# Decoder layer: causal self-attention, cross-attention and ternary-weight feed-forward

A Trainium2 kernel in raw Bass, and a series of changes to it. Each change is traced through the code, then its result is given.

Each batch's self-attention and cross-attention is cut into four head-group units, and every engine walks the same `PLAN` of events, acting on those that concern it. Queries and keys are split into three parts that together keep fp32 precision, written to DRAM scratch, and loaded as stacks into `qst` and `kst`. TensorE forms scores twice: once in `score` for the row maxima, and once in `ring`, which ScalarE exponentiates into `prob`; the value products of a pair of units gather in `oacc`. The feed-forward part quantizes its weights to ternary values on VectorE, using the mean magnitude from `wsum`. Counting semaphores order the engines, some with thresholds numbered from `PLAN` (`misc_read`, `ring_ready`, `s_read` and others), some with fixed counts (`wq_step`).

## The inputs

The reference program's inputs, by name, type and shape:

~~~text
x: float32 [4, 512, 128]
ctx_1024: float32 [4, 77, 128]
L0_attn_qkv_w: float32 [128, 384]
L0_attn_qkv_b: float32 [384]
L0_attn_proj_w: float32 [128, 128]
L0_attn_proj_b: float32 [128]
L0_xattn_Wq: float32 [128, 128]
L0_xattn_bq: float32 [128]
L0_xattn_Wk: float32 [128, 128]
L0_xattn_bk: float32 [128]
L0_xattn_Wv: float32 [128, 128]
L0_xattn_bv: float32 [128]
L0_xattn_Wo: float32 [128, 128]
L0_xattn_bo: float32 [128]
L0_ffn_w1: float32 [512, 128]
L0_ffn_b1: float32 [512]
L0_ffn_w2: float32 [128, 512]
L0_ffn_b2: float32 [128]
~~~

## The kernel

This version passes the check below. Parts that the changes do not touch are left out, as marked.

~~~python
from contextlib import ExitStack
import numpy as np
import concourse.bass as bass
from concourse import mybir
ALU = mybir.AluOpType
ACT = mybir.ActivationFunctionType
AX = mybir.AxisListType
F32 = mybir.dt.float32
BF16 = mybir.dt.bfloat16
P = 128
B, T, C = 4, 512, 128
NT = T // P
H, D = 16, 8
HU = 4
NU = H // HU
NB = 3
FEAT = 512
LCTX = 77
EPS = 1e-5
WARM = 10
MASKED = -3.0e38
ROUND = 12582912.0
QSCALE = 1.0 / float(np.sqrt(np.float32(D)))
QPART = (0, 0, 0, 1, 1, 2)
KPART = (0, 1, 2, 0, 1, 0)
RUNS = {QPART: ((0, 0, 3), (1, 0, 2), (2, 0, 1)), KPART: ((0, 1, 3), (0, 1, 2), (0, 1, 1))}
NBLK = len(QPART) + 1
MROW = len(QPART) * D
NSTACK = 5
NV = 4
BEFORE = {
    "self": {"stats": -3.95, "norm": -3.75, "turn": -3.45, "q": -3.15, "k": -2.8, "v": -2.45, "write": -2.05},
    "cross": {"stats": -3.95, "norm": -3.75, "turn": -3.45, "q": -3.15, "write": -2.75},
}
OF_UNIT = {"load": -1.8, "score": 0.5, "msplit": 1.0, "mturn": 1.45, "vslot": 1.8, "prob": 2.12, "value": 3.1,
           "spread": 0.8, "oout": 3.95}
AFTER = {"oturn": 3.3, "oturn 1": 4.15, "aturn": 4.45, "oproj": 4.75, "fstats": 5.1, "fscale": 5.3, "frows": 5.6,
         "fturn": 6.0, "fup": 6.3, "fup 1": 6.3, "fnorm": 7.3, "fquant": 7.6, "fquant 1": 7.8, "fhturn": 8.1,
         "fhturn 1": 8.4, "fdown": 8.7, "fdown 1": 9.0, "fstore": 9.0}
SCHUNKS = {
    "self": [(3, j, 1, 512) for j in range(HU)] + [(2, j, 1, 384) for j in range(HU)]
            + [(1, 0, 2, 256), (1, 2, 2, 256), (0, 0, 4, 128)],
    "cross": [(i, 0, 4, LCTX) for i in range(NT)],
}
PCHUNKS = {
    "self": [[(0, 0, 0), (1, 0, 512)], [(2, 0, 0), (3, 0, 512)],
             [(0, 3, 0), (0, 1, 128), (1, 3, 512), (1, 1, 640)],
             [(2, 3, 0), (2, 1, 128), (3, 3, 512), (3, 1, 640)],
             [(0, 2, 0), (1, 2, 256), (2, 2, 512), (3, 2, 768)]],
    "cross": [[(0, 0, 0), (1, 0, 512)], [(2, 0, 0), (3, 0, 512)]],
}
PROJ = {"self": ("q", "k", "v"), "cross": ("q",)}
def _units():
    def batch(kind, b, pairs=(0, 1)):
        return [(kind, b, 2 * p + e) for p in pairs for e in range(2)]
    return (batch("self", 0) + batch("self", 1) + batch("self", 2)
            + batch("cross", 0, (0,)) + batch("self", 3, (0,)) + batch("cross", 0, (1,)) + batch("self", 3, (1,))
            + batch("cross", 1) + batch("cross", 2) + batch("cross", 3))
UNITS = _units()
FIRST = {(k, b): UNITS.index((k, b, 0)) for k, b, _ in UNITS}
LAST = {(k, b): UNITS.index((k, b, NU - 1)) for k, b, _ in UNITS}
def _plan():
    marks = []
    def at(when, *events):
        marks.extend((when, e) for e in events)
    for (kind, b), u0 in FIRST.items():
        if (kind, b) != ("self", 0):
            for what in ("stats", "norm", "turn") + PROJ[kind] + ("write",):
                at(u0 + BEFORE[kind][what], (what, kind, b))
    for u, (kind, b, g) in enumerate(UNITS):
        if u >= NU:
            at(u + OF_UNIT["load"], ("load", u))
        n = len(SCHUNKS[kind])
        for c in range(n):
            at(u + (c + OF_UNIT["score"]) / n, ("score", u, c))
        for what in ("msplit", "mturn", "vslot"):
            at(u + OF_UNIT[what], (what, u))
        n = len(PCHUNKS[kind])
        for c in range(n):
            at(u + OF_UNIT["prob"] + c / n, ("prob", u, c))
        n = NT if kind == "self" else 1
        for kt in range(n):
            at(u + OF_UNIT["value"] + OF_UNIT["spread"] * kt / n, ("value", u, kt))
        if u % 2:
            at(u + OF_UNIT["oout"], ("oout", u))
    for (kind, b), u1 in LAST.items():
        for what in ("oturn", "oturn 1", "aturn", "oproj"):
            at(u1 + AFTER[what], (what[:5], kind, b) + ((int(what[-1] == "1"),) if what[:5] == "oturn" else ()))
        if kind == "cross":
            for what in ("fstats", "fscale", "frows", "fturn", "fup", "fnorm", "fquant", "fhturn", "fdown", "fstore"):
                if what in ("fup", "fquant", "fhturn", "fdown"):
                    at(u1 + AFTER[what], (what, b, 0))
                    at(u1 + AFTER[what + " 1"], (what, b, 1))
                else:
# ... lines 95 to 98 left out
PLAN = _plan()
MISC_USES = ("turn", "q", "k", "v", "mturn", "oturn", "aturn", "oproj", "fturn", "fdown")
RING_USES = ("prob", "fup", "fhturn")
def number(events, names):
    return {e: n for n, e in enumerate([e for e in events if e[0] in names])}
FIRST_KEYS = ("k", "self", 0)
MISC = number(PLAN, MISC_USES)
RING = number(PLAN, RING_USES)
SCORE = number(PLAN, ("score",))
JOB = number(PLAN, ("stats",))
OPAND = number(PLAN, ("q", "k"))
LOADS = number(PLAN, ("load",))
OUTS = number(PLAN, ("aturn",))
MASKS = number([e for e in PLAN if e[0] == "prob" and UNITS[e[1]][0] == "self"], ("prob",))
def before(numbers, event, names):
    found = None
    for e in PLAN[:PLAN.index(event)]:
        if e[0] in names:
            found = e
    return found
def decoder(nc, x, ctx_t, w_qkv, b_qk, b_v, w_p, b_p, xw_q, xb_q, xw_k, xb_k, xw_v, xb_v, xw_o, xb_o,
            w1_t, b1, w2_t, b2, out):
    with ExitStack() as ctx:
        def sb(name, shape, dt=F32):
            return ctx.enter_context(nc.sbuf_tensor(name, shape, dt))
        def ps(name, shape, dt=F32):
            return ctx.enter_context(nc.psum_tensor(name, shape, dt))
        def sem(name):
            return ctx.enter_context(nc.semaphore(name))
# ... lines 128 to 198 left out
        scratch = nc.dram_tensor("scratch", [2, 2, NBLK, P, T], BF16, kind="Internal").ap()
        cscratch = nc.dram_tensor("cscratch", [NBLK, P, B * LCTX], BF16, kind="Internal").ap()
# ... lines 201 to 247 left out
        def tiles(b):
            return x_sb[:, NT * b:NT * b + NT, :]
        def misc_free(eng, event):
            if MISC[event] and event != FIRST_KEYS:
                eng.wait_ge(misc_read, MISC[event])
        def bank(event):
            return oacc if event == FIRST_KEYS else misc
        def misc_written(eng, event):
            eng.wait_ge(misc_ready, MISC[event] + 1)
        def ring_slot(event):
            return RING[event] % 2
        def ring_free(eng, event):
            if RING[event] >= 2:
                eng.wait_ge(ring_read[ring_slot(event)], RING[event] // 2)
        def ring_written(eng, event):
            eng.wait_ge(ring_ready, RING[event] + 1)
        def ring_used(eng, event):
            eng.wait_ge(ring_read[ring_slot(event)], RING[event] // 2 + 1)
        def loads_of(u):
            return 16 * sum(2 if UNITS[v][0] == "self" else 1 for v in range(u % NSTACK, u + 1, NSTACK))
        def written_after(kind, b):
            n = 0
            for e in PLAN:
                if e[0] == "write":
                    n += 16 * 3 * (2 if e[1] == "self" else 1)
                    if e[1:] == (kind, b):
                        return n
        def earlier(event, names):
            return before(None, event, names)
        @block.sync
        def _(sp):
            xv = x.rearrange("b (i p) c -> b p i c", p=P)
            ov = out.rearrange("b (i p) c -> b p i c", p=P)
            sp.dma_start(tiles(0), xv[0]).then_inc(x_loaded[0], 16)
            sp.dma_start(bv_bc[:, :], b_v.to_broadcast([P, C])).then_inc(w_loaded, 16)
            sp.dma_start(bp_bc[:, :], b_p.to_broadcast([P, C])).then_inc(w_loaded, 16)
# ... lines 284 to 288 left out
            sp.dma_start(xbv_bc[:, :], xb_v.to_broadcast([P, C])).then_inc(c_loaded, 16)
            sp.dma_start(w1_sb[:, :], w1_t).then_inc(f_loaded, 16)
            sp.dma_start(w2_sb[:, :], w2_t).then_inc(f_loaded, 16)
            sp.dma_start(b1_bc[:, :], b1.to_broadcast([P, FEAT])).then_inc(f_loaded, 16)
            sp.dma_start(b2_bc[:, :], b2.to_broadcast([P, C])).then_inc(f_loaded, 16)
            sp.dma_start(wp_sb[:, :], w_p).then_inc(f_loaded, 16)
            sp.dma_start(xwq_sb[:, :], xw_q).then_inc(f_loaded, 16)
            sp.dma_start(xwo_sb[:, :], xw_o).then_inc(f_loaded, 16)
            sp.dma_start(xbo_bc[:, :], xb_o.to_broadcast([P, C])).then_inc(f_loaded, 16)
            sp.wait_ge(filled, 2)
            for n in range(2):
                for r in range(2):
                    sp.dma_start(scratch[r, n, NBLK - 1], filler[:, n, :]).then_inc(fill_written, 16)
            sp.dma_start(cscratch[NBLK - 1], filler[:, 1, 0:B * LCTX]).then_inc(fill_written, 16)
            for b in range(1, B):
                sp.dma_start(tiles(b), xv[b]).then_inc(x_loaded[b], 16)
            def write_rows(to, part, where, order):
                row = 0
                for first, step, blocks in RUNS[order]:
                    src = part[:, first:first + blocks, :] if step else \
                        part[:, first:first + 1, :].to_broadcast([P, blocks, part.shape[2]])
                    sp.dma_start(where[row:row + blocks].rearrange("r p t -> p r t"), src).then_inc(to, 16)
                    row += blocks
            def stack_source(where, g):
                return where[:, 32 * g:32 * g + 32, :].rearrange("r (d j) t -> r d (j t)", j=HU)
            def flat(stack):
                return stack[0:NBLK * D].rearrange("p j t -> p (j t)")
            def context_keys():
                sp.wait_ge(ctx_split, 4)
                write_rows(ctx_written, cparts, cscratch, KPART)
                sp.wait_ge(ctx_written, 48)
                sp.wait_ge(c_clear, 1)
                for g in range(NU):
                    sp.dma_start(flat(kcst[g]), stack_source(cscratch, g)).then_inc(ctx_stacked, 16)
            for event in PLAN:
                what = event[0]
                if what == "write":
                    _, kind, b = event
                    job = JOB[("stats", kind, b)]
                    if job >= 2:
                        old = [e for e, n in JOB.items() if n == job - 2][0]
                        for g in range(NU):
                            v = UNITS.index((old[1], old[2], g))
                            sp.wait_ge(stacked[v % NSTACK], loads_of(v))
                    for n, order in enumerate((QPART, KPART)[:2 if kind == "self" else 1]):
                        sp.wait_ge(split, OPAND[("qk"[n], kind, b)] + 1)
                        write_rows(written, parts[n], scratch[job % 2, n], order)
                elif what == "load":
# ... lines 337 to 342 left out
                    if u < NSTACK:
                        sp.wait_ge(q_clear, u + 1)
                        sp.wait_ge(k_clear, u + 1)
                    else:
                        v = u - NSTACK
                        sp.wait_ge(ring_ready, RING[("prob", v, len(PCHUNKS[UNITS[v][0]]) - 1)] + 1)
                    n = u % NSTACK
                    sp.dma_start(flat(qst[n]), stack_source(scratch[job % 2, 0], g)).then_inc(stacked[n], 16)
                    if kind == "self":
                        sp.dma_start(flat(kst[n]), stack_source(scratch[job % 2, 1], g)).then_inc(stacked[n], 16)
                    if u == NU - 1:
                        context_keys()
# ... lines 355 to 365 left out
        def _(pool):
            nc.gpsimd.memset(half[:, :], -0.5)
            nc.gpsimd.memset(ident[:, :], 0.0)
            nc.gpsimd.memset(maskb[:, :], 0.0)
            nc.gpsimd.memset(ones[:, :], 1.0).then_inc(const_a, 1)
            pool.wait_ge(const_a, 1)
            nc.gpsimd.affine_select(out=ident[:, :], in_=ident[:, :], compare_op=ALU.not_equal, fill=1.0, base=0,
# ... lines 373 to 375 left out
            pool.wait_ge(const_a, 3)
            nc.gpsimd.tensor_copy(identb[:, :], ident[:, :]).then_inc(const_b, 1)
            def clear_values():
                for n in range(NV):
                    nc.gpsimd.memset(vst[n][:, :, :, :], 0.0).then_inc(v_clear, 1)
                nc.gpsimd.memset(vctx[:, :, :, :], 0.0).then_inc(v_clear, 1)
                pool.wait_ge(v_clear, NV + 1)
                nc.gpsimd.memset(vctx[0:LCTX, :, :, D:D + 1], 1.0).then_inc(v_clear, 1)
                nc.gpsimd.memset(vcomp[:, :, :, :, D:D + 1], 1.0).then_inc(v_clear, 1)
                pool.wait_ge(v_clear, NV + 3)
            for event in PLAN:
                what = event[0]
                if what == "norm":
                    _, kind, b = event
                    job = JOB[("stats", kind, b)]
                    pool.wait_ge(stats, job + 1)
                    nc.gpsimd.tensor_scalar(nmean[:, :], mv[:, :, 0], -1.0, None, ALU.mult)
                    nc.gpsimd.tensor_scalar(var_eps[:, :], mv[:, :, 1], EPS, None, ALU.add).then_inc(rstd_steps, 1)
                    if job:
                        pool.wait_ge(xn_done, NT * job)
                    pool.wait_ge(rstd_steps, 3 * job + 1)
                    nc.gpsimd.tensor_tensor(rstd[:, :], var_eps[:, :], half[:, :], ALU.pow).then_inc(rstd_steps, 1)
                    pool.wait_ge(rstd_steps, 3 * job + 2)
                    nc.gpsimd.tensor_tensor(shift[:, :], nmean[:, :], rstd[:, :], ALU.mult).then_inc(rstd_steps, 1)
                    if job == 0:
                        for n in range(NSTACK):
# ... lines 402 to 405 left out
                elif what == "turn":
                    _, kind, b = event
                    job = JOB[("stats", kind, b)]
                    pool.wait_ge(xn_done, NT * (job + 1))
                    if kind == "cross" and b == 0:
                        pool.wait_ge(f_loaded, 128)
                    bias = bp_bc if kind == "self" else xbo_bc
                    nc.gpsimd.tensor_tensor(tiles(b), tiles(b), bias[:, :].unsqueeze(1).to_broadcast([P, NT, C]),
                                            ALU.add).then_inc(xb_done, 1)
                elif what in ("q", "k"):
                    n, o = int(what == "k"), OPAND[event]
                    pool.wait_ge(part1, o + 1)
                    nc.gpsimd.tensor_tensor(parts[n][:, 2, :], rest[n][:, :], parts[n][:, 1, :], ALU.subtract)\
                        .then_inc(split, 1)
                elif what == "vslot":
                    u = event[1]
                    kind, b, g = UNITS[u]
                    p, e = g // 2, g % 2
                    if u >= NV:
                        pool.wait_ge(pv, u - NV + 1)
                    if kind == "self":
                        misc_read_v = MISC[("v", kind, b)] + 1
                        pool.wait_ge(misc_read, misc_read_v)
                        src, dst = vcomp[:, b % 2, :, 8 * p:8 * p + 8, :], vst[u % NV][:, :, :, 16 * e:16 * e + D + 1]
# ... lines 430 to 434 left out
                elif what == "msplit":
                    u = event[1]
                    nm = nmax[:, u % 2]
                    pool.wait_ge(s_read, SCORE[("score", u, len(SCHUNKS[UNITS[u][0]]) - 1)] + 1)
                    if u >= 2:
                        misc_written(pool, ("mturn", u - 2))
                    if u:
                        pool.wait_ge(m_split, 4 * u)
                    nc.gpsimd.tensor_scalar(mparts[:, u % 2, 0], nm, 1.0, None, ALU.mult).then_inc(m_split, 1)
                    pool.wait_ge(m_split, 4 * u + 1)
                    nc.gpsimd.tensor_tensor(mrest[:, :, :], nm, mparts[:, u % 2, 0], ALU.subtract).then_inc(m_split, 1)
                    pool.wait_ge(m_split, 4 * u + 2)
                    nc.gpsimd.tensor_scalar(mparts[:, u % 2, 1], mrest[:, :, :], 1.0, None, ALU.mult).then_inc(m_split, 1)
                    pool.wait_ge(m_split, 4 * u + 3)
                    nc.gpsimd.tensor_tensor(mparts[:, u % 2, 2], mrest[:, :, :], mparts[:, u % 2, 1], ALU.subtract).then_inc(m_split, 1)
                elif what == "prob" and UNITS[event[1]][0] == "self":
                    _, u, c = event
# ... lines 452 to 461 left out
                elif what == "fscale":
# ... lines 463 to 467 left out
                    if b:
                        pool.wait_ge(f_rows, 5 * b)
                    nc.gpsimd.tensor_tensor(fvar[:, 1, :], fvar[:, 0, :], half[:, :], ALU.pow).then_inc(f_scale, 1)
                elif what == "frows":
                    b = event[1]
                    pool.wait_ge(f_cen, b + 1)
                    nc.gpsimd.tensor_tensor(tiles(b), tiles(b), b2_bc[:, :].unsqueeze(1).to_broadcast([P, NT, C]),
                                            ALU.add).then_inc(f_xb, 1)
                elif what == "fnorm":
                    b = event[1]
# ... lines 478 to 482 left out
        def _(act_e):
# ... lines 484 to 488 left out
            for event in PLAN:
# ... lines 490 to 528 left out
                elif what == "prob":
# ... lines 530 to 534 left out
                    n = ring_slot(event)
                    nc.scalar.activation(prob[u % 2][0:rows, c, :], ring[0:rows, n, :], ACT.Exp).then_inc(ring_read[n], 1)
                elif what == "oout":
                    u = event[1]
                    act_e.wait_ge(pv, u + 1)
                    old = [e for e in PLAN if e[0] == "oturn"]
                    if u // 2 >= 2:
                        kind, b, g = UNITS[u - 4]
                        misc_written(act_e, ("oturn", kind, b, g // 2))
                    nc.scalar.activation(o_sb[:, (u // 2) % 2, :], oacc[:, :], ACT.Copy).then_inc(o_out, 1)
                elif what == "aturn":
                    misc_written(act_e, event)
# ... lines 547 to 573 left out
        def _(pe):
            def context():
                pe.wait_ge(c_loaded, 96)
                nc.tensor.matmul(score[:, 0, 0:B * LCTX], xwk_sb[:, :], ctxT[:, :], start=True, stop=True)\
                    .then_inc(ctx_mm, 1)
                for b in range(B):
                    mm = nc.tensor.matmul(score[0:LCTX, 1, b * C:b * C + C], ctxT[:, b * LCTX:(b + 1) * LCTX],
                                          xwv_sb[:, :], start=True, stop=True)
                mm.then_inc(ctx_mm, 1)
                pe.wait_ge(wq_step, 2)
                nc.tensor.matmul(oacc[:, 0:2], ones[:, :], wsum[:, :], start=True, stop=True).then_inc(wq_mm, 1)
            def turned(rows, to, n):
                for i in range(n):
                    mm = nc.tensor.transpose(to[:, i * P:i * P + P], rows[:, i, :], ident[:, :])
                return mm
            pe.wait_ge(const_b, 3)
            pe.wait_ge(w_loaded, 64)
            for event in PLAN:
                what = event[0]
                if what in MISC_USES:
# ... lines 594 to 599 left out
                elif what == "q":
# ... lines 601 to 603 left out
                    w = wq_scaled[:, int(event[1] == "cross"), :]
                    nc.tensor.matmul(misc[:, :], w, xnT[:, :], start=True, stop=True).then_inc(misc_ready, 1)
                elif what == "k":
                    nc.tensor.matmul(bank(event)[:, :], wqkv_sb[:, C:2 * C], xnT[:, :], start=True, stop=True).then_inc(misc_ready, 1)
                elif what == "v":
                    for i in range(NT):
                        mm = nc.tensor.matmul(misc[:, i * C:i * C + C], xnT[:, i * P:i * P + P], wqkv_sb[:, 2 * C:3 * C],
                                              start=True, stop=True)
                    mm.then_inc(misc_ready, 1)
                    if event[2] == 0:
                        context()
                elif what == "score":
                    _, u, c = event
                    kind, b, g = UNITS[u]
                    i, j0, nj, keys = SCHUNKS[kind][c]
                    n, slot = SCORE[event], u % NSTACK
                    if u == 0 and c == 0:
                        pe.wait_ge(filled, 1)
                        for _ in range(WARM):
                            nc.tensor.matmul(ring[:, 0, 0:T], identb[:, :], filler[:, 0, :], start=True, stop=True)
                    if c == 0:
                        pe.wait_ge(stacked[slot], loads_of(u))
                        if u == 0:
                            pe.wait_ge(ctx_read, 2)
                        if kind == "cross" and b == 0 and g == 0:
                            pe.wait_ge(ctx_stacked, 16 * NU)
                    if n >= 2:
                        pe.wait_ge(s_read, n - 1)
                    for j in range(j0, j0 + nj):
                        o = score[:, n % 2, (j - j0) * keys:(j - j0 + 1) * keys]
                        k = kst[slot][:, j, 0:keys] if kind == "self" else kcst[g][:, j, b * LCTX:(b + 1) * LCTX]
                        mm = nc.tensor.matmul(o, qst[slot][:, j, i * P:i * P + P], k, start=(j == j0), stop=True,
                                              skip_group_check=True)
                        if kind == "self":
                            mm = nc.tensor.matmul(o[:, keys - P:keys], identb[:, :], maskb[:, :], start=False, stop=True,
                                                  skip_group_check=True)
                    mm.then_inc(s_ready, 1)
                elif what == "mturn":
                    u = event[1]
                    pe.wait_ge(m_split, 4 * (u + 1))
                    nc.tensor.transpose(miscb[0:NB * HU * NT, 0:P], mparts[:, u % 2].rearrange("p r j i -> p (r j i)"),
                                        identb[:, :]).then_inc(misc_ready, 1)
                elif what == "prob":
                    _, u, c = event
                    kind, b, g = UNITS[u]
                    n, slot = ring_slot(event), u % NSTACK
                    if c == 0:
                        pe.wait_ge(m_loaded, 16 * (u + 1))
                    started = set()
# ... lines 653 to 659 left out
                elif what == "value":
# ... lines 661 to 664 left out
                    if kt == 0:
                        pe.wait_ge(vslots, u + 1)
                        if u == 0:
                            pe.wait_ge(wq_step, 3)
                        if e == 0 and u:
                            pe.wait_ge(o_out, u // 2)
                    last = max(where[(j, kt)][0] for j in range(HU))
                    if kind == "self":
                        pe.wait_ge(masked, MASKS[("prob", u, last)] + 1)
                    else:
                        for c in range(len(PCHUNKS[kind])):
# ... lines 676 to 693 left out
                elif what == "oproj":
                    w = wp_sb if event[1] == "self" else xwo_sb
                    if event[1:] == ("self", 0):
                        pe.wait_ge(f_loaded, 128)
                    pe.wait_ge(misc_read, MISC[("aturn",) + event[1:]] + 1)
                    for i in range(NT):
# ... lines 700 to 707 left out
                elif what == "fup":
                    _, b, p = event
                    pe.wait_ge(misc_read, MISC[("fturn", b)] + 1)
                    if b == 0:
                        pe.wait_ge(wq_step, 10)
                    for i in range(2):
                        t = 2 * p + i
# ... lines 715 to 735 left out
        def _(dve):
            def words(t):
                return t[:, :, :].rearrange("p j t -> p (j t)").bitcast(F32)
            two_ones = float(np.array([0x3F803F80], np.uint32).view(np.float32)[0])
            nc.vector.memset(filler[:, 0, :], 0.0).then_inc(filled, 1)
            nc.vector.memset(filler[:, 1, :], 1.0).then_inc(filled, 1)
            nc.vector.memset(words(qst[0]), 0.0).then_inc(q_clear, 1)
            def row_stats(steps, number, to, b):
                for i in range(NT):
                    nc.vector.bn_stats(stat6[:, i, :], x_sb[:, NT * b + i, :]).then_inc(steps, 1)
                dve.wait_ge(steps, NT * (number + 1))
                for i in range(NT):
                    last = nc.vector.bn_aggr(to[:, i, :], stat6[:, i, :])
                return last
            def clear_the_rest():
                for n in range(1, NSTACK):
                    nc.vector.memset(words(qst[n]), 0.0).then_inc(q_clear, 1)
                for g in range(NU):
                    last = nc.vector.memset(words(kcst[g]), 0.0)
                last.then_inc(c_clear, 1)
            def context():
                dve.wait_ge(v_clear, NV + 3)
                dve.wait_ge(c_loaded, 96)
                dve.wait_ge(ctx_mm, 2)
                nc.vector.tensor_tensor(
                    vctx[0:LCTX, :, :, 0:D], score[0:LCTX, 1, :].rearrange("p (b h d) -> p b h d", b=B, d=D),
                    xbv_bc[0:LCTX, :].rearrange("p (h d) -> p h d", d=D).unsqueeze(1).to_broadcast([LCTX, B, H, D]), ALU.add)\
                    .then_inc(ctx_read, 1)
                dve.wait_ge(ctx_read, 2)
                r = wtmp[:, 0:B * LCTX]
                nc.vector.tensor_scalar(cparts[:, 0, :], kctx[:, :], 1.0, None, ALU.mult).then_inc(ctx_split, 1)
                dve.wait_ge(ctx_split, 1)
                nc.vector.tensor_tensor(r, kctx[:, :], cparts[:, 0, :], ALU.subtract).then_inc(ctx_split, 1)
                dve.wait_ge(ctx_split, 2)
                nc.vector.tensor_scalar(cparts[:, 1, :], r, 1.0, None, ALU.mult).then_inc(ctx_split, 1)
                dve.wait_ge(ctx_split, 3)
                nc.vector.tensor_tensor(cparts[:, 2, :], r, cparts[:, 1, :], ALU.subtract).then_inc(ctx_split, 1)
            def ternary_weights():
                dve.wait_ge(wq_mm, 1)
                nc.vector.tensor_scalar(wmean[:, :], oacc[:, 0:2], 1.0 / (C * FEAT), 1e-5, ALU.mult, ALU.max)\
                    .then_inc(wq_step, 1)
                dve.wait_ge(wq_step, 3)
                nc.vector.reciprocal(wscale[:, :], wmean[:, :]).then_inc(wq_step, 1)
                dve.wait_ge(wq_step, 4)
                dve.wait_ge(ctx_split, 4)
                for n, (w, q) in enumerate(((w1_sb, w1_q), (w2_sb, w2_q))):
                    nc.vector.tensor_scalar(wtmp[:, :], w[:, :], wscale[:, n:n + 1], ROUND, ALU.mult, ALU.add)\
                        .then_inc(wq_step, 1)
                    dve.wait_ge(wq_step, 5 + 3 * n)
                    nc.vector.tensor_scalar(w[:, :], wtmp[:, :], ROUND, 1.0, ALU.subtract, ALU.min).then_inc(wq_step, 1)
                    dve.wait_ge(wq_step, 6 + 3 * n)
                    nc.vector.tensor_scalar(q[:, :], w[:, :], -1.0, None, ALU.max).then_inc(wq_step, 1)
            for event in PLAN:
                what = event[0]
                if what == "stats":
                    _, kind, b = event
                    job = JOB[event]
                    if job:
                        dve.wait_ge(xn_done, NT * job)
                    if kind == "self":
                        dve.wait_ge(x_loaded[b], 16)
                    else:
                        dve.wait_ge(misc_read, MISC[("oproj", "self", b)] + 1)
                    row_stats(stat_steps, job, mv, b).then_inc(stats, 1)
                elif what in ("q", "k"):
                    n, cross = int(what == "k"), int(event[1] == "cross")
                    bias = bqk_sb[:, 1:2] if n else bq_scaled[:, cross:cross + 1]
                    dve.wait_ge(part0, OPAND[event] + 1)
                    old = earlier(event, (what,))
                    if old:
                        dve.wait_ge(split, OPAND[old] + 1)
                    nc.vector.scalar_tensor_tensor(out=rest[n][:, :], in0=bank(event)[:, :], scalar=bias, in1=parts[n][:, 0, :],
                                                   op0=ALU.add, op1=ALU.subtract).then_inc(misc_read, 1)
                    dve.wait_ge(misc_read, MISC[event] + 1)
                    nc.vector.tensor_scalar(parts[n][:, 1, :], rest[n][:, :], 1.0, None, ALU.mult).then_inc(part1, 1)
                    if event == FIRST_KEYS:
                        clear_the_rest()
                        dve.wait_ge(f_loaded, 128)
                        for n, w in enumerate((w1_sb, w2_sb)):
                            nc.vector.tensor_reduce(wsum[:, n:n + 1], w[:, :], AX.X, ALU.add,
                                                    apply_absolute_value=True).then_inc(wq_step, 1)
                elif what == "v":
                    _, kind, b = event
                    misc_written(dve, event)
                    if b == 0:
                        dve.wait_ge(v_clear, NV + 3)
                    if b >= 2:
                        dve.wait_ge(vslots, UNITS.index((kind, b - 2, NU - 1)) + 1)
                    nc.vector.tensor_tensor(
                        vcomp[:, b % 2, :, :, 0:D], misc[:, :].rearrange("p (i h d) -> p i h d", i=NT, d=D),
                        bv_bc[:, :].rearrange("p (h d) -> p h d", d=D).unsqueeze(1).to_broadcast([P, NT, H, D]), ALU.add)\
                        .then_inc(misc_read, 1)
                    if b == 0:
                        context()
                        ternary_weights()
                elif what == "score":
                    _, u, c = event
                    i, j0, nj, keys = SCHUNKS[UNITS[u][0]][c]
                    n = SCORE[event]
                    if c == 0 and u >= 2:
                        dve.wait_ge(m_split, 4 * (u - 1))
                    dve.wait_ge(s_ready, n + 1)
                    nc.vector.tensor_reduce(nmax[:, u % 2, j0:j0 + nj, i],
                                            score[:, n % 2, 0:nj * keys].rearrange("p (j k) -> p j k", j=nj),
                                            AX.X, ALU.max, negate=True).then_inc(s_read, 1)
                elif what == "oturn":
                    _, kind, b, pair = event
# ... lines 843 to 850 left out
                    nc.vector.tensor_tensor(
                        attn[:, :, 64 * pair:64 * pair + 64].rearrange("p i (n d) -> p i n d", d=D),
                        t[:, :, 0:D].rearrange("p (i n) d -> p i n d", i=NT),
                        rden[:, :].rearrange("p (i n) -> p i n", i=NT).unsqueeze(3).to_broadcast([P, NT, 8, D]),
                        ALU.mult).then_inc(misc_read, 1)
                elif what == "oproj":
                    _, kind, b = event
# ... lines 858 to 861 left out
                elif what == "fstats":
                    b = event[1]
                    dve.wait_ge(misc_read, MISC[("oproj", "cross", b)] + 1)
                    row_stats(f_steps, b, fmv, b).then_inc(f_stats, 1)
                    dve.wait_ge(f_stats, b + 1)
                    for i in range(NT):
                        last = nc.vector.tensor_scalar(cen[:, i, :], x_sb[:, NT * b + i, :], fmv[:, i, 0:1], None,
                                                       ALU.subtract)
                    last.then_inc(f_cen, 1)
                    dve.wait_ge(f_cen, b + 1)
                    nc.vector.tensor_reduce(amax[:, :], cen[:, :, :], AX.X, ALU.max, apply_absolute_value=True)\
                        .then_inc(f_rows, 1)
                elif what == "frows":
                    b = event[1]
                    dve.wait_ge(f_rows, 5 * b + 1)
                    dve.wait_ge(f_scale, 2 * b + 2)
                    nc.vector.tensor_tensor(sc[:, 0, :], amax[:, :], fvar[:, 1, :], ALU.mult).then_inc(f_rows, 1)
                    dve.wait_ge(f_rows, 5 * b + 2)
                    nc.vector.tensor_scalar(sc[:, 1, :], sc[:, 0, :], 1e-5, 1.0 / 127.0, ALU.max, ALU.mult).then_inc(f_rows, 1)
                    dve.wait_ge(f_rows, 5 * b + 3)
                    nc.vector.reciprocal(sc[:, 2, :], sc[:, 1, :]).then_inc(f_rows, 1)
# ... lines 883 to 945 left out
def _columns():
    return [D * (8 * (g // 2) + 2 * j + g % 2) + d for g in range(NU) for d in range(D) for j in range(HU)]
def kernel(**inputs):
# ... lines 949 to 976 left out
    args = [nc.dram_tensor("in_" + k, v.shape, mybir.dt.from_np(v.dtype), kind="ExternalInput").ap()
            for k, v in arrays.items()]
    out = nc.dram_tensor("out", (B, T, C), F32, kind="ExternalOutput").ap()
# ... lines 980 to 983 left out
~~~

## The check

Each version is built for the chip and then run in the instruction-level simulator with its race detector on. The run must end, and the outputs must be finite and agree with the reference within bounds. A version can fail by a data race (a PSUM bank conflict among them), a semaphore race, a deadlock, NaN or inf, wrong values, a read of memory that it has not written, or a refusal by the build. The simulator fills memory that was never written with NaN and refuses most reads of bytes that still belong to an earlier tile.

## Change 1, to the kernel above

~~~diff
--- before.py
+++ after.py
@@ -317,7 +317,7 @@
                 sp.wait_ge(ctx_split, 4)
                 write_rows(ctx_written, cparts, cscratch, KPART)
                 sp.wait_ge(ctx_written, 48)
-                sp.wait_ge(c_clear, 1)
+                sp.wait_ge(c_clear, NU)
                 for g in range(NU):
                     sp.dma_start(flat(kcst[g]), stack_source(cscratch, g)).then_inc(ctx_stacked, 16)
             for event in PLAN:
@@ -417,6 +417,10 @@
                     pool.wait_ge(part1, o + 1)
                     nc.gpsimd.tensor_tensor(parts[n][:, 2, :], rest[n][:, :], parts[n][:, 1, :], ALU.subtract)\
                         .then_inc(split, 1)
+                    if event == FIRST_KEYS:
+                        for g in range(NU):
+                            nc.gpsimd.memset(kcst[g][:, :, :].rearrange("p j t -> p (j t)").bitcast(F32), 0.0)\
+                                .then_inc(c_clear, 1)
                 elif what == "vslot":
                     u = event[1]
                     kind, b, g = UNITS[u]
@@ -580,8 +584,6 @@
                     mm = nc.tensor.matmul(score[0:LCTX, 1, b * C:b * C + C], ctxT[:, b * LCTX:(b + 1) * LCTX],
                                           xwv_sb[:, :], start=True, stop=True)
                 mm.then_inc(ctx_mm, 1)
-                pe.wait_ge(wq_step, 2)
-                nc.tensor.matmul(oacc[:, 0:2], ones[:, :], wsum[:, :], start=True, stop=True).then_inc(wq_mm, 1)
             def turned(rows, to, n):
                 for i in range(n):
                     mm = nc.tensor.transpose(to[:, i * P:i * P + P], rows[:, i, :], ident[:, :])
@@ -640,6 +642,9 @@
                     mm.then_inc(s_ready, 1)
                 elif what == "mturn":
                     u = event[1]
+                    if u == 0:
+                        pe.wait_ge(wq_step, 2)
+                        nc.tensor.matmul(oacc[:, 0:2], ones[:, :], wsum[:, :], start=True, stop=True).then_inc(wq_mm, 1)
                     pe.wait_ge(m_split, 4 * (u + 1))
                     nc.tensor.transpose(miscb[0:NB * HU * NT, 0:P], mparts[:, u % 2].rearrange("p r j i -> p (r j i)"),
                                         identb[:, :]).then_inc(misc_ready, 1)
@@ -747,12 +752,6 @@
                 for i in range(NT):
                     last = nc.vector.bn_aggr(to[:, i, :], stat6[:, i, :])
                 return last
-            def clear_the_rest():
-                for n in range(1, NSTACK):
-                    nc.vector.memset(words(qst[n]), 0.0).then_inc(q_clear, 1)
-                for g in range(NU):
-                    last = nc.vector.memset(words(kcst[g]), 0.0)
-                last.then_inc(c_clear, 1)
             def context():
                 dve.wait_ge(v_clear, NV + 3)
                 dve.wait_ge(c_loaded, 96)
@@ -808,12 +807,6 @@
                                                    op0=ALU.add, op1=ALU.subtract).then_inc(misc_read, 1)
                     dve.wait_ge(misc_read, MISC[event] + 1)
                     nc.vector.tensor_scalar(parts[n][:, 1, :], rest[n][:, :], 1.0, None, ALU.mult).then_inc(part1, 1)
-                    if event == FIRST_KEYS:
-                        clear_the_rest()
-                        dve.wait_ge(f_loaded, 128)
-                        for n, w in enumerate((w1_sb, w2_sb)):
-                            nc.vector.tensor_reduce(wsum[:, n:n + 1], w[:, :], AX.X, ALU.add,
-                                                    apply_absolute_value=True).then_inc(wq_step, 1)
                 elif what == "v":
                     _, kind, b = event
                     misc_written(dve, event)
@@ -827,7 +820,18 @@
                         .then_inc(misc_read, 1)
                     if b == 0:
                         context()
-                        ternary_weights()
+                        for n in range(1, NSTACK):
+                            nc.vector.memset(words(qst[n]), 0.0).then_inc(q_clear, 1)
+                        dve.wait_ge(f_loaded, 128)
+                        for n, w in enumerate((w1_sb, w2_sb)):
+                            nc.vector.tensor_reduce(wsum[:, n:n + 1], w[:, :], AX.X, ALU.add,
+                                                    apply_absolute_value=True).then_inc(wq_step, 1)
+                elif event == ("mturn", 0):
+                    dve.wait_ge(wq_mm, 1)
+                    nc.vector.tensor_scalar(wmean[:, :], oacc[:, 0:2], 1.0 / (C * FEAT), 1e-5, ALU.mult, ALU.max)\
+                        .then_inc(wq_step, 1)
+                elif event == ("mturn", NU):
+                    ternary_weights()
                 elif what == "score":
                     _, u, c = event
                     i, j0, nj, keys = SCHUNKS[UNITS[u][0]][c]
~~~

The change moves the `kcst` clears to GpSimd, the `wsum` reductions and product to later events, and calls `ternary_weights` at `("mturn", NU)` after a separate `wmean` step at `("mturn", 0)`. Two things are to be checked: whether `oacc[:, 0:2]` holds the `wsum` product at every read that forms `wmean`, and whether each `wq_step` threshold matches the increments its waiter needs.

The two `wsum` reductions bring `wq_step` to 2. At `("mturn", 0)`, time 1.45, TensorE waits for 2 and writes `oacc[:, 0:2]`, and VectorE forms `wmean`, increment three. The first `value` event, at 3.1, waits for 3, so this read finds the product intact.

`ternary_weights` still opens with `dve.wait_ge(wq_mm, 1)` and reads `oacc[:, 0:2]` again, now at `("mturn", 4)`, time 5.45. `oout` copies `oacc[:, :]` behind `pv`, so `value` matmuls write that bank: unit 2 at 5.1, 5.3, 5.5 and 5.7. `wq_mm` has stood at 1 since `("mturn", 0)` and orders VectorE against none of them. TensorE goes on from `mturn` 4 to `("value", 2, 2)` while VectorE reads. Under the Trainium skill's "PSUM — Partial Sum Buffer", two engines in one bank and quadrant collide whatever their columns.

The counts are a second fault. The repeated step is increment four, so `dve.wait_ge(wq_step, 4)` no longer waits for `reciprocal`. It stands below the `oacc` read, so the bank conflict is met first.

Verdict: it fails with a data race.

Result: the version failed with a data race.

~~~text
PsumBankConflict: PSUM bank conflict (core 0): DVE READ(oacc) and the earlier PE WRITE(oacc) both use PSUM bank 6, partitions 0-31, and nothing orders them: the earlier instruction is PE instruction #310 and engine DVE is only synchronized with PE instructions through #308. Two engines may not access one 2048-byte PSUM bank within the same 32-partition quadrant at the same time, reads included and whether or not their bytes overlap (here partitions 0-31 on PE and 0-127 on DVE): the bank is one single-ported RAM per partition and the hardware does not arbitrate. On trn2 the NEFF runs to completion and NRT reports TRAINIUM_NC_ERROR_TYPE_PSUM_COLLISION (NRT_EXEC_COMPLETED_WITH_ERR, code 1004), a colliding read can return corrupted data and a colliding Activation or DVE write is mostly dropped; measured for every pairing of a PE write, an Activation read or write and a DVE read or write in one block, clean across quadrants and across banks. Order the two with a semaphore wait, or put them on different banks. (neuron-cc's scheduler fences such pairs, in a pass concourse does not run; Tile serializes the accesses to each PSUM bank.)
[cut]
~~~

## Change 2, to the kernel above

~~~diff
--- before.py
+++ after.py
@@ -317,7 +317,7 @@
                 sp.wait_ge(ctx_split, 4)
                 write_rows(ctx_written, cparts, cscratch, KPART)
                 sp.wait_ge(ctx_written, 48)
-                sp.wait_ge(c_clear, 1)
+                sp.wait_ge(c_clear, NU)
                 for g in range(NU):
                     sp.dma_start(flat(kcst[g]), stack_source(cscratch, g)).then_inc(ctx_stacked, 16)
             for event in PLAN:
@@ -417,6 +417,10 @@
                     pool.wait_ge(part1, o + 1)
                     nc.gpsimd.tensor_tensor(parts[n][:, 2, :], rest[n][:, :], parts[n][:, 1, :], ALU.subtract)\
                         .then_inc(split, 1)
+                    if event == FIRST_KEYS:
+                        for g in range(NU):
+                            nc.gpsimd.memset(kcst[g][:, :, :].rearrange("p j t -> p (j t)").bitcast(F32), 0.0)\
+                                .then_inc(c_clear, 1)
                 elif what == "vslot":
                     u = event[1]
                     kind, b, g = UNITS[u]
@@ -580,8 +584,6 @@
                     mm = nc.tensor.matmul(score[0:LCTX, 1, b * C:b * C + C], ctxT[:, b * LCTX:(b + 1) * LCTX],
                                           xwv_sb[:, :], start=True, stop=True)
                 mm.then_inc(ctx_mm, 1)
-                pe.wait_ge(wq_step, 2)
-                nc.tensor.matmul(oacc[:, 0:2], ones[:, :], wsum[:, :], start=True, stop=True).then_inc(wq_mm, 1)
             def turned(rows, to, n):
                 for i in range(n):
                     mm = nc.tensor.transpose(to[:, i * P:i * P + P], rows[:, i, :], ident[:, :])
@@ -640,6 +642,9 @@
                     mm.then_inc(s_ready, 1)
                 elif what == "mturn":
                     u = event[1]
+                    if u == 0:
+                        pe.wait_ge(wq_step, 2)
+                        nc.tensor.matmul(oacc[:, 0:2], ones[:, :], wsum[:, :], start=True, stop=True).then_inc(wq_mm, 1)
                     pe.wait_ge(m_split, 4 * (u + 1))
                     nc.tensor.transpose(miscb[0:NB * HU * NT, 0:P], mparts[:, u % 2].rearrange("p r j i -> p (r j i)"),
                                         identb[:, :]).then_inc(misc_ready, 1)
@@ -747,12 +752,6 @@
                 for i in range(NT):
                     last = nc.vector.bn_aggr(to[:, i, :], stat6[:, i, :])
                 return last
-            def clear_the_rest():
-                for n in range(1, NSTACK):
-                    nc.vector.memset(words(qst[n]), 0.0).then_inc(q_clear, 1)
-                for g in range(NU):
-                    last = nc.vector.memset(words(kcst[g]), 0.0)
-                last.then_inc(c_clear, 1)
             def context():
                 dve.wait_ge(v_clear, NV + 3)
                 dve.wait_ge(c_loaded, 96)
@@ -771,13 +770,9 @@
                 dve.wait_ge(ctx_split, 3)
                 nc.vector.tensor_tensor(cparts[:, 2, :], r, cparts[:, 1, :], ALU.subtract).then_inc(ctx_split, 1)
             def ternary_weights():
-                dve.wait_ge(wq_mm, 1)
-                nc.vector.tensor_scalar(wmean[:, :], oacc[:, 0:2], 1.0 / (C * FEAT), 1e-5, ALU.mult, ALU.max)\
-                    .then_inc(wq_step, 1)
                 dve.wait_ge(wq_step, 3)
                 nc.vector.reciprocal(wscale[:, :], wmean[:, :]).then_inc(wq_step, 1)
                 dve.wait_ge(wq_step, 4)
-                dve.wait_ge(ctx_split, 4)
                 for n, (w, q) in enumerate(((w1_sb, w1_q), (w2_sb, w2_q))):
                     nc.vector.tensor_scalar(wtmp[:, :], w[:, :], wscale[:, n:n + 1], ROUND, ALU.mult, ALU.add)\
                         .then_inc(wq_step, 1)
@@ -808,12 +803,6 @@
                                                    op0=ALU.add, op1=ALU.subtract).then_inc(misc_read, 1)
                     dve.wait_ge(misc_read, MISC[event] + 1)
                     nc.vector.tensor_scalar(parts[n][:, 1, :], rest[n][:, :], 1.0, None, ALU.mult).then_inc(part1, 1)
-                    if event == FIRST_KEYS:
-                        clear_the_rest()
-                        dve.wait_ge(f_loaded, 128)
-                        for n, w in enumerate((w1_sb, w2_sb)):
-                            nc.vector.tensor_reduce(wsum[:, n:n + 1], w[:, :], AX.X, ALU.add,
-                                                    apply_absolute_value=True).then_inc(wq_step, 1)
                 elif what == "v":
                     _, kind, b = event
                     misc_written(dve, event)
@@ -827,7 +816,18 @@
                         .then_inc(misc_read, 1)
                     if b == 0:
                         context()
-                        ternary_weights()
+                        for n in range(1, NSTACK):
+                            nc.vector.memset(words(qst[n]), 0.0).then_inc(q_clear, 1)
+                        dve.wait_ge(f_loaded, 128)
+                        for n, w in enumerate((w1_sb, w2_sb)):
+                            nc.vector.tensor_reduce(wsum[:, n:n + 1], w[:, :], AX.X, ALU.add,
+                                                    apply_absolute_value=True).then_inc(wq_step, 1)
+                elif event == ("mturn", 0):
+                    dve.wait_ge(wq_mm, 1)
+                    nc.vector.tensor_scalar(wmean[:, :], oacc[:, 0:2], 1.0 / (C * FEAT), 1e-5, ALU.mult, ALU.max)\
+                        .then_inc(wq_step, 1)
+                elif event == ("mturn", NU):
+                    ternary_weights()
                 elif what == "score":
                     _, u, c = event
                     i, j0, nj, keys = SCHUNKS[UNITS[u][0]][c]
~~~

The change moves the `kcst` clears to GpSimd, delays the `wsum` work, forms `wmean` at `("mturn", 0)`, and runs the rest of `ternary_weights` at `("mturn", NU)` without its `ctx_split` wait. Two things are to be checked: whether writes to `wtmp` are ordered after `context` has read it, and whether `oacc[:, 0:2]` is free when the `wsum` product is written and intact until `wmean` is formed.

`context` writes `r`, 308 columns of `wtmp`, at its second `ctx_split` step and reads it at the third and fourth. On VectorE's queue the `wsum` reductions come after `context` and bring `wq_step` to 2. TensorE's product waits for 2, the `wmean` step waits for `wq_mm` and makes 3, and `reciprocal` makes 4. The first write of `wtmp` stands behind `dve.wait_ge(wq_step, 4)`. VectorE's queue is strict FIFO in the Trainium skill's "PSUM — Partial Sum Buffer", so the fourth `ctx_split` step is over by then. Six more steps give the 10 that `fup` awaits.

`oacc` first holds the `FIRST_KEYS` product. VectorE reads it after `part0` and waits for that read through `misc_read` before it reaches the reductions, so `wq_step` at 2 means `oacc` is free. The product is issued at `("mturn", 0)`, 1.45. `("value", 0, 0)`, at 3.1, waits for `wq_step` at 3, which only the `wmean` step supplies. The later `ternary_weights` reads `wmean` and leaves `oacc` alone, so nothing meets the `value` matmuls.

Verdict: it passes the check.

Result: the version passed the check.

## Change 3, on top of change 2

~~~diff
--- before.py
+++ after.py
@@ -32,8 +32,12 @@
     "self": {"stats": -3.95, "norm": -3.75, "turn": -3.45, "q": -3.15, "k": -2.8, "v": -2.45, "write": -2.05},
     "cross": {"stats": -3.95, "norm": -3.75, "turn": -3.45, "q": -3.15, "write": -2.75},
 }
-OF_UNIT = {"load": -1.8, "score": 0.5, "msplit": 1.0, "mturn": 1.45, "vslot": 1.8, "prob": 2.12, "value": 3.1,
-           "spread": 0.8, "oout": 3.95}
+OF_UNIT = {
+    "self": {"load": 0.01, "score": 0.33, "msplit": 1.03, "mturn": 1.45, "prob": 2.08, "value": 3.37, "spread": 0.81,
+             "oout": 3.91, "vslot": 0.14},
+    "cross": {"load": 0.01, "score": 0.33, "msplit": 1.03, "mturn": 1.45, "prob": 2.08, "value": 3.37, "spread": 0.81,
+              "oout": 3.91, "vslot": 0.14},
+}
 AFTER = {"oturn": 3.3, "oturn 1": 4.15, "aturn": 4.45, "oproj": 4.75, "fstats": 5.1, "fscale": 5.3, "frows": 5.6,
          "fturn": 6.0, "fup": 6.3, "fup 1": 6.3, "fnorm": 7.3, "fquant": 7.6, "fquant 1": 7.8, "fhturn": 8.1,
          "fhturn 1": 8.4, "fdown": 8.7, "fdown 1": 9.0, "fstore": 9.0}
@@ -50,12 +54,11 @@
     "cross": [[(0, 0, 0), (1, 0, 512)], [(2, 0, 0), (3, 0, 512)]],
 }
 PROJ = {"self": ("q", "k", "v"), "cross": ("q",)}
+ORDER = [("self", 0, 0), ("self", 0, 1), ("self", 1, 0), ("self", 1, 1), ("self", 2, 0), ("self", 2, 1),
+         ("self", 3, 0), ("self", 3, 1), ("cross", 0, 0), ("cross", 0, 1), ("cross", 1, 0), ("cross", 1, 1),
+         ("cross", 2, 0), ("cross", 2, 1), ("cross", 3, 0), ("cross", 3, 1)]
 def _units():
-    def batch(kind, b, pairs=(0, 1)):
-        return [(kind, b, 2 * p + e) for p in pairs for e in range(2)]
-    return (batch("self", 0) + batch("self", 1) + batch("self", 2)
-            + batch("cross", 0, (0,)) + batch("self", 3, (0,)) + batch("cross", 0, (1,)) + batch("self", 3, (1,))
-            + batch("cross", 1) + batch("cross", 2) + batch("cross", 3))
+    return [(kind, b, 2 * p + e) for kind, b, p in ORDER for e in range(2)]
 UNITS = _units()
 FIRST = {(k, b): UNITS.index((k, b, 0)) for k, b, _ in UNITS}
 LAST = {(k, b): UNITS.index((k, b, NU - 1)) for k, b, _ in UNITS}
@@ -69,20 +72,20 @@
                 at(u0 + BEFORE[kind][what], (what, kind, b))
     for u, (kind, b, g) in enumerate(UNITS):
         if u >= NU:
-            at(u + OF_UNIT["load"], ("load", u))
+            at(u + OF_UNIT[kind]["load"], ("load", u))
         n = len(SCHUNKS[kind])
         for c in range(n):
-            at(u + (c + OF_UNIT["score"]) / n, ("score", u, c))
+            at(u + (c + OF_UNIT[kind]["score"]) / n, ("score", u, c))
         for what in ("msplit", "mturn", "vslot"):
-            at(u + OF_UNIT[what], (what, u))
+            at(u + OF_UNIT[kind][what], (what, u))
         n = len(PCHUNKS[kind])
         for c in range(n):
-            at(u + OF_UNIT["prob"] + c / n, ("prob", u, c))
+            at(u + OF_UNIT[kind]["prob"] + c / n, ("prob", u, c))
         n = NT if kind == "self" else 1
         for kt in range(n):
-            at(u + OF_UNIT["value"] + OF_UNIT["spread"] * kt / n, ("value", u, kt))
+            at(u + OF_UNIT[kind]["value"] + OF_UNIT[kind]["spread"] * kt / n, ("value", u, kt))
         if u % 2:
-            at(u + OF_UNIT["oout"], ("oout", u))
+            at(u + OF_UNIT[kind]["oout"], ("oout", u))
     for (kind, b), u1 in LAST.items():
         for what in ("oturn", "oturn 1", "aturn", "oproj"):
             at(u1 + AFTER[what], (what[:5], kind, b) + ((int(what[-1] == "1"),) if what[:5] == "oturn" else ()))
~~~

The change gives `OF_UNIT` separate tables per kind with new event times and lists `UNITS` from `ORDER`, every self unit before the cross units. Two things are to be checked: whether the wait on `pv` at `oout` can be met given where the unit's last `value` event falls in `PLAN`, and whether `load` and `vslot` refill `qst`, `kst` and `vst` slots only after their last reads.

For a self unit the last `value` event is at u + 3.37 + 0.81 · 3/4 = u + 3.98, behind `oout` at u + 3.91. They sit on different queues, and the `prob` chunk it needs is at u + 2.68, ahead of `oout` on ScalarE, so `pv` can arrive. `load` waits for the last `prob` of unit u − 5, and `vslot` for `pv` at u − 3, which is unit u − 4. Both hold.

`ORDER` puts cross batch 0 at units 16 to 19 and cross batch 3 at 28 to 31. So `("stats", "cross", 3)`, job 7, stands at 24.05 and `("fstats", 0)` at 24.1, and both use `stat6` through `row_stats`. Job 7's `bn_aggr` reads are announced first by `stats`, which GpSimd awaits at `norm`, 24.25. Between them VectorE has `("score", 24, 0)`, whose `m_split` wait of 92 belongs to unit 22 and whose `s_ready` needs nothing of job 7. `fstats` waits for `oproj`, at 23.75. Its `bn_stats` overwrites `stat6` with no wait covering those reads. VectorE's queue order alone, with no wait on those reads or on a later VectorE instruction, does not meet the check's ordering rule.

Verdict: it fails with a data race.

Result: the version failed with a data race.

~~~text
RaceCondition: Single-core race (core 0)
WRITE(stat6) without proper synchronization with prior op READ(stat6) which is DVE instruction #342, but this WRITE is only synchronized with DVE instructions through #341.
Prior Instruction I-4994 : DVE BNStatsAggregate wait:S[stat_steps]>=32 out=[dt.float32@mv_set:[[8, 128], [1, 2]]] in=[dt.float32@stat6_set:[[24, 128], [1, 6]]] 
Current Instruction I-5002 : DVE BNStats wait:S[misc_read]>=65 out=[dt.float32@stat6_set:[[24, 128], [1, 6]]] in=[dt.float32@x_sb_set:[[2048, 128], [1, 128]]]  update:S[f_steps]++1
~~~

## Change 4, to the kernel above

~~~diff
--- before.py
+++ after.py
@@ -785,6 +785,7 @@
                     nc.vector.tensor_scalar(w[:, :], wtmp[:, :], ROUND, 1.0, ALU.subtract, ALU.min).then_inc(wq_step, 1)
                     dve.wait_ge(wq_step, 6 + 3 * n)
                     nc.vector.tensor_scalar(q[:, :], w[:, :], -1.0, None, ALU.max).then_inc(wq_step, 1)
+            dve.wait_ge(x_loaded[0], 16)
             for event in PLAN:
                 what = event[0]
                 if what == "stats":
@@ -792,11 +793,17 @@
                     job = JOB[event]
                     if job:
                         dve.wait_ge(xn_done, NT * job)
-                    if kind == "self":
-                        dve.wait_ge(x_loaded[b], 16)
-                    else:
+                    if kind == "cross":
                         dve.wait_ge(misc_read, MISC[("oproj", "self", b)] + 1)
                     row_stats(stat_steps, job, mv, b).then_inc(stats, 1)
+                    if job == 0:
+                        clear_the_rest()
+                        dve.wait_ge(f_loaded, 128)
+                        for n, w in enumerate((w1_sb, w2_sb)):
+                            nc.vector.tensor_reduce(wsum[:, n:n + 1], w[:, :], AX.X, ALU.add,
+                                                    apply_absolute_value=True).then_inc(wq_step, 1)
+                        for n in range(1, B):
+                            dve.wait_ge(x_loaded[n], 16)
                 elif what in ("q", "k"):
                     n, cross = int(what == "k"), int(event[1] == "cross")
                     bias = bqk_sb[:, 1:2] if n else bq_scaled[:, cross:cross + 1]
@@ -808,12 +815,6 @@
                                                    op0=ALU.add, op1=ALU.subtract).then_inc(misc_read, 1)
                     dve.wait_ge(misc_read, MISC[event] + 1)
                     nc.vector.tensor_scalar(parts[n][:, 1, :], rest[n][:, :], 1.0, None, ALU.mult).then_inc(part1, 1)
-                    if event == FIRST_KEYS:
-                        clear_the_rest()
-                        dve.wait_ge(f_loaded, 128)
-                        for n, w in enumerate((w1_sb, w2_sb)):
-                            nc.vector.tensor_reduce(wsum[:, n:n + 1], w[:, :], AX.X, ALU.add,
-                                                    apply_absolute_value=True).then_inc(wq_step, 1)
                 elif what == "v":
                     _, kind, b = event
                     misc_written(dve, event)
~~~

The change moves `clear_the_rest` and the `wsum` reductions to follow the first `stats` job, and gathers VectorE's `x_loaded` waits at the start and after that job. Two things are to be checked: whether the `wsum` product is written to `oacc` only after the `FIRST_KEYS` result there has been read, and whether the `f_loaded` and `x_loaded` waits can complete without later VectorE work.

The reductions now bring `wq_step` to 2 before VectorE reaches `FIRST_KEYS`, so `pe.wait_ge(wq_step, 2)` in `context` no longer speaks for `oacc`. TensorE calls `context()` after the `v` matmuls of batch 0. `v` is one of `MISC_USES`, and `misc_free`, which exempts `FIRST_KEYS` and the event numbered 0, asks `misc_read` for `MISC[event]`. With `k` ahead of `v`, that count includes increment `MISC[FIRST_KEYS] + 1`, which VectorE's `scalar_tensor_tensor` raises on reading `bank(event)`, itself behind `part0`. The `wsum` product therefore follows the last read of the keys in `oacc`.

The sync queue issues `tiles(0)` first and the eight `f_loaded` transfers, 8 × 16 = 128, before its wait for `filled` at 2. VectorE's two `filler` memsets supply that 2 ahead of `dve.wait_ge(x_loaded[0], 16)`. The queue then issues the filler writes and `tiles(1)` to `tiles(3)`, needing nothing more from VectorE. Job 0 raises `stats` before the waits that now follow it, so GpSimd proceeds. Each later self job reads `x_sb` after VectorE has passed `x_loaded[n]` for n = 1 to 3, so no read lacks its wait and no circle forms.

Verdict: it passes the check.

Result: the version passed the check.
